# Second layernorm statistics for batches 0 to 2: sums taken in the combine step on VectorE, centred squares on ScalarE, finish on GpSimd

A Trainium2 kernel in raw Bass, reviewed for correctness before it was run.

## The reference

~~~python
import numpy as np
import jax
import jax.numpy as jnp
def _softmax(x, axis=-1):
    return jax.nn.softmax(x, axis=axis)
def _gelu(x):
    return jax.nn.gelu(x, approximate=True)
def _silu(x):
    return jax.nn.silu(x)
def _sigmoid(x):
    return jax.nn.sigmoid(x)
def _layernorm(x, axis=-1, eps=1e-05):
    m = jnp.mean(x, axis=axis, keepdims=True)
    v = jnp.var(x, axis=axis, keepdims=True)
    return (x - m) / jnp.sqrt(v + eps)
def _scatter_add(tgt, idx, src, axis=0):
    return tgt.at[idx].add(src)
def _segment_sum(src, seg, n):
    return jax.ops.segment_sum(src, seg, n)
kernel_name = 'mk_seq_postln_d1_jaxref_r8_8e675a'
def setup_inputs(seed: int=0):
    np.random.seed(seed)
    _w = jnp.asarray
    def _L0_attn_setup():
        import jax, jax.numpy as jnp
        import numpy as np
        D_MODEL = 256
        N_HEADS = 16
        D_K = D_MODEL // N_HEADS
        EPS = 1e-06
        key = jax.random.key(seed)
        ks = jax.random.split(key, 9)
        s = 1.0 / np.sqrt(D_MODEL)
        return {'x': jax.random.normal(ks[0], (4, 512, D_MODEL), dtype=jnp.float32), 'Wq': jax.random.normal(ks[1], (D_MODEL, D_MODEL), dtype=jnp.float32) * s, 'bq': jnp.zeros((D_MODEL,), dtype=jnp.float32), 'Wk': jax.random.normal(ks[2], (D_MODEL, D_MODEL), dtype=jnp.float32) * s, 'bk': jnp.zeros((D_MODEL,), dtype=jnp.float32), 'Wv': jax.random.normal(ks[3], (D_MODEL, D_MODEL), dtype=jnp.float32) * s, 'bv': jnp.zeros((D_MODEL,), dtype=jnp.float32), 'Wo': jax.random.normal(ks[4], (D_MODEL, D_MODEL), dtype=jnp.float32) * s, 'bo': jnp.zeros((D_MODEL,), dtype=jnp.float32)}
    _L0_attn_in = _L0_attn_setup()
    def _L0_ffn_setup():
        import jax, jax.numpy as jnp
        import numpy as np
        H = 256
        E = 8
        TOPK = 2
        I_MOE = 128
        I_SH = 512
        def _silu_and_mul(gu):
            g, u = jnp.split(gu, 2, axis=-1)
            return jax.nn.silu(g) * u
        key = jax.random.key(seed)
        ks = jax.random.split(key, 6)
        s = lambda *sh: 1.0 / np.sqrt(sh[-2])
        hidden_states = jax.random.normal(ks[0], (2, 128, H), dtype=jnp.float32)
        w_gate = jax.random.normal(ks[1], (H, E), dtype=jnp.float32) * (1.0 / np.sqrt(H))
        w_gate_up = jax.random.normal(ks[2], (E, H, 2 * I_MOE), dtype=jnp.float32) * (1.0 / np.sqrt(H))
        w_down = jax.random.normal(ks[3], (E, I_MOE, H), dtype=jnp.float32) * (1.0 / np.sqrt(I_MOE))
        w_sh_gate_up = jax.random.normal(ks[4], (H, 2 * I_SH), dtype=jnp.float32) * (1.0 / np.sqrt(H))
        w_sh_down = jax.random.normal(ks[5], (I_SH, H), dtype=jnp.float32) * (1.0 / np.sqrt(I_SH))
        return {'hidden_states': hidden_states, 'w_gate': w_gate, 'w_gate_up': w_gate_up, 'w_down': w_down, 'w_sh_gate_up': w_sh_gate_up, 'w_sh_down': w_sh_down}
    _L0_ffn_in = _L0_ffn_setup()
    _d = {'L0_attn_x': _L0_attn_in['x'], 'L0_attn_Wq': _L0_attn_in['Wq'], 'L0_attn_bq': _L0_attn_in['bq'], 'L0_attn_Wk': _L0_attn_in['Wk'], 'L0_attn_bk': _L0_attn_in['bk'], 'L0_attn_Wv': _L0_attn_in['Wv'], 'L0_attn_bv': _L0_attn_in['bv'], 'L0_attn_Wo': _L0_attn_in['Wo'], 'L0_attn_bo': _L0_attn_in['bo'], 'L0_ffn_w_gate': _L0_ffn_in['w_gate'], 'L0_ffn_w_gate_up': _L0_ffn_in['w_gate_up'], 'L0_ffn_w_down': _L0_ffn_in['w_down'], 'L0_ffn_w_sh_gate_up': _L0_ffn_in['w_sh_gate_up'], 'L0_ffn_w_sh_down': _L0_ffn_in['w_sh_down']}
    _x0 = _d['L0_attn_x']
    _d['L0_attn_x'] = jax.random.normal(jax.random.fold_in(jax.random.key(seed), 1), (4, 512, 256), dtype=_x0.dtype)
    del _x0
    return _d
def reference(L0_attn_x, L0_attn_Wq, L0_attn_bq, L0_attn_Wk, L0_attn_bk, L0_attn_Wv, L0_attn_bv, L0_attn_Wo, L0_attn_bo, L0_ffn_w_gate, L0_ffn_w_gate_up, L0_ffn_w_down, L0_ffn_w_sh_gate_up, L0_ffn_w_sh_down):
    def _L0_attn_ref(x, Wq, bq, Wk, bk, Wv, bv, Wo, bo):
        import jax, jax.numpy as jnp
        import numpy as np
        D_MODEL = 256
        N_HEADS = 16
        D_K = D_MODEL // N_HEADS
        EPS = 1e-06
        b, n, _ = x.shape
        h, d = (N_HEADS, D_K)
        def proj(W, bias):
            y = jnp.einsum('bnm,dm->bnd', x, W) + bias
            return y.reshape(b, n, h, d).transpose(0, 2, 1, 3)
        Q = jax.nn.relu(proj(Wq, bq))
        K = jax.nn.relu(proj(Wk, bk))
        V = proj(Wv, bv)
        pos = jnp.arange(n, dtype=x.dtype)
        decay = jnp.exp(-pos / n)[None, None, :, None]
        Q = Q * decay
        K = K * decay
        KV = jnp.einsum('bhnd,bhne->bhde', K, V)
        Ksum = K.sum(axis=2)
        Z = 1.0 / (jnp.einsum('bhnd,bhd->bhn', Q, Ksum)[..., None] + EPS)
        out = jnp.einsum('bhnd,bhde->bhne', Q, KV) * Z
        out = out.transpose(0, 2, 1, 3).reshape(b, n, h * d)
        return jnp.einsum('bnm,dm->bnd', out, Wo) + bo
    def _L0_ffn_ref(hidden_states, w_gate, w_gate_up, w_down, w_sh_gate_up, w_sh_down):
        import jax, jax.numpy as jnp
        import numpy as np
        H = 256
        E = 8
        TOPK = 2
        I_MOE = 128
        I_SH = 512
        def _silu_and_mul(gu):
            g, u = jnp.split(gu, 2, axis=-1)
            return jax.nn.silu(g) * u
        orig_shape = hidden_states.shape
        x = hidden_states.reshape(-1, orig_shape[-1])
        router_logits = x @ w_gate
        probs = jax.nn.softmax(router_logits, axis=-1)
        topk_w, topk_ids = jax.lax.top_k(probs, TOPK)
        topk_w = topk_w / jnp.sum(topk_w, axis=-1, keepdims=True)
        combine = jnp.sum(topk_w[..., None] * jax.nn.one_hot(topk_ids, E, dtype=x.dtype), axis=1)
        gu = jnp.einsum('th,ehf->etf', x, w_gate_up)
        act = _silu_and_mul(gu)
        eo = jnp.einsum('eti,eih->eth', act, w_down)
        routed = jnp.einsum('te,eth->th', combine, eo)
        shared = _silu_and_mul(x @ w_sh_gate_up) @ w_sh_down
        return (routed + shared).reshape(orig_shape)
    x = L0_attn_x
    x = _layernorm(x + _L0_attn_ref(x, L0_attn_Wq, L0_attn_bq, L0_attn_Wk, L0_attn_bk, L0_attn_Wv, L0_attn_bv, L0_attn_Wo, L0_attn_bo), axis=-1)
    x = _layernorm(x + _L0_ffn_ref(x, L0_ffn_w_gate, L0_ffn_w_gate_up, L0_ffn_w_down, L0_ffn_w_sh_gate_up, L0_ffn_w_sh_down), axis=-1)
    return x
_drawn_inputs = setup_inputs
def setup_inputs(seed=0):
    import zlib
    import numpy as np
    out = dict(_drawn_inputs(seed))
    spreads = {'L0_attn_bq': (0.0, 0.339),
     'L0_attn_bk': (0.0, 0.394),
     'L0_attn_bv': (0.0, 0.1),
     'L0_attn_bo': (0.0, 0.1)}
    factors = {}
    for name, (base, spread) in spreads.items():
        noise = np.random.default_rng([zlib.crc32(name.encode()), seed]).standard_normal(out[name].shape)
        drawn = base * np.exp(spread * noise) if base else spread * noise
        out[name] = jnp.asarray(drawn.astype(out[name].dtype))
    for name, factor in factors.items():
        out[name] = (out[name] * factor).astype(out[name].dtype)
    return out
~~~

## The kernel before

This version passed the check below.

Parts that the change does not touch are left out, as marked.

~~~python
from contextlib import ExitStack
import numpy as np
import concourse.bass as bass
from concourse import mybir
F32 = mybir.dt.float32
F32R = mybir.dt.float32r
BF16 = mybir.dt.bfloat16
I32 = mybir.dt.int32
U32 = mybir.dt.uint32
ALU = mybir.AluOpType
ACT = mybir.ActivationFunctionType
AX = mybir.AxisListType
P = 128
NB, SEQ, D = 4, 512, 256
KD = D // P
NH, DH = 16, 16
HB = P // DH
NE, TOPK, IM, IS = 8, 2, 128, 512
CS = IS // P
TB = SEQ // P
T = NB * TB
TOK = NB * SEQ
NT = -(-((TOK * TOPK + NE * (P - 1)) // P) // 4) * 4
REG = TOK + P
SPARE = NE * REG
EPS_ATT, EPS_LN = 1e-6, 1e-5
AW = KD * 2 * D + KD * D + KD * D
WKV, WQ, WO = 0, KD * 2 * D, KD * 2 * D + KD * D
SH_GU = 0
SH_DN = SH_GU + KD * 2 * IS
EX = SH_DN + CS * D
EX_W = KD * 2 * IM + D
FW = EX + NE * EX_W
CHUNK = 512
NCH = FW // CHUNK
TAG = 2
HEAT = 12
DT = D + TAG + 1
UNIT = 2
EARLY_B = 3
LAST_ACT = 1
RING = 4
WORDS = NT // RING + 1
WORD_TILES = RING + 2
NTW = (WORDS + 1) * RING
E_BITS = (NE - 1).bit_length()
C_ID, C_BLK = 0, P
C_HEAD = C_BLK + P
C_DEC = C_HEAD + HB
C_EPS = C_DEC + TB
C_IOTA = C_EPS + TB
C_TRI = C_IOTA + NE
C_TILE = C_TRI + P
C_TOK = C_TILE + NTW
C_FILL = C_TOK + T
NC_ = C_FILL + TAG
RSQRT_MAGIC = 0x5F3759DF
def build(nc, xT, x, watt, batt, bq, wffn, wgate, consts, out):
    x_scat = nc.dram_tensor("x_slots", [SPARE + P, DT], F32).ap()
    y_scat = nc.dram_tensor("y_pairs", [2 * TOK, D], F32).ap()
    ctx = ExitStack()
    with ctx:
        def sb(name, shape, dt=F32):
            return ctx.enter_context(nc.sbuf_tensor(name, shape, dt))
        def sem(name):
            return ctx.enter_context(nc.semaphore(name))
# ... lines 67 to 71 left out
        b_row = sb("b_row", [P, 3 * D], F32R)
        bq_sb = sb("bq_sb", [P, KD])
        wg_sb = sb("wg_sb", [P, KD, NE])
        wa_hi = sb("wa_hi", [P, AW], F32R)
        wa_lo = sb("wa_lo", [P, AW], F32R)
        wf_hi = sb("wf_hi", [P, FW], F32R)
        wf_lo = sb("wf_lo", [P, FW], F32R)
        stage = sb("stage", [P, 2, CHUNK])
        xt_raw = sb("xt_raw", [P, 2, KD, SEQ])
        xt_hi = sb("xt_hi", [P, 2, KD, SEQ], F32R)
        xt_lo = sb("xt_lo", [P, 2, KD, SEQ], F32R)
        x1 = sb("x1", [P, T, DT])
        wa_raw = x1[:, T // 2:, :].rearrange("p t d -> p (t d)")[:, 0:AW]
        k_sb = sb("k_sb", [P, TB, D])
        v_sb = sb("v_sb", [P, TB, KD, P + 1])
        q_t = sb("q_t", [P, KD, SEQ])
        kvm = sb("kvm", [P, KD, P + HB])
        z = sb("z", [P, 2, KD, HB])
        o_sb = sb("o_sb", [P, TB, DT])
        ot_hi = sb("ot_hi", [P, KD, SEQ], F32R)
        ot_lo = sb("ot_lo", [P, KD, SEQ], F32R)
        x1_t = sb("x1_t", [P, KD, SEQ])
        x1t_hi = sb("x1t_hi", [P, NB, KD, SEQ], F32R)
        x1t_lo = sb("x1t_lo", [P, NB, KD, SEQ], F32R)
        warm = sb("warm", [P, 2])
        stat = sb("stat", [P, TB, 6])
        mv = sb("mv", [P, NB, TB, 2])
        nw = sb("nw", [P, NB, 4, TB])
        logit = sb("logit", [P, T, NE])
        top_v = sb("top_v", [P, T, 8])
        top_i = sb("top_i", [P, T, 8], U32)
        ix_f = sb("ix_f", [P, T, TOPK])
        hot = sb("hot", [P, TOPK, T * NE])
        hot_m = sb("hot_m", [P, T * NE], BF16)
        pos = sb("pos", [P, T * NE])
        slot = sb("slot", [P, TOPK, T], U32)
        gaps = sb("gaps", [P, 2, T])
        half = sb("half", [P, 1])
        ew = sb("ew", [P, RING])
        base = sb("base", [P, NB + 1, NE])
        pad_row = sb("pad_row", [P, NE], I32)
        row_f = sb("row_f", [P, 2, NTW])
        row_i = sb("row_i", [P, NTW], I32)
        cnt = sb("cnt", [P, 6, NE])
        cnt_i = sb("cnt_i", [P, 2, NE], I32)
        te_c, te_n = (k_sb[:, 2 * n:2 * n + 2, :].rearrange("p a d -> p (a d)")[:, 0:NTW * NE].rearrange(
            "p (t e) -> p t e", e=NE) for n in range(2))
        te_f = sb("te_f", [P, NTW])
        dst = sb("dst", [P, NT], U32)
        te_w = sb("te_w", [1, WORDS])
        te_i = sb("te_i", [1, WORDS], I32)
        b_raw = k_sb[:, 0:3, :].rearrange("p a d -> p (a d)")
        fill = sb("fill", [P, DT])
        sg, hf = xt_raw[:, 0], xt_raw[:, 1]
        hh_hi = xt_hi[:, :, :, :].rearrange("p a k n -> p (a k) n")
        hh_lo = xt_lo[:, :, :, :].rearrange("p a k n -> p (a k) n")
# ... lines 128 to 139 left out
        def homes(o):
            return o.rearrange("p (n i j d) -> p n i j d", n=1, i=UNIT, j=TOPK, d=D)
        def flat(o, dims):
            return o.rearrange(f"p {dims} -> p ({dims})")
# ... lines 144 to 147 left out
        n_pair = len(free)
        pair = [free[n % n_pair][:, 0] for n in range(T // UNIT)]
        ident = cst[:, C_ID:C_ID + P]
        blk = cst[:, C_BLK:C_BLK + P]
        headm = cst[:, C_HEAD:C_HEAD + HB]
        bank = [ctx.enter_context(nc.psum_tensor(f"bank{i}", [P, 512], F32)) for i in range(8)]
        lg_bank = bank[7][:, 0:TB * NE]
        def norm_work(n):
            return bank[n][:, 512 - 2 * TB:512].rearrange("p (n o t) -> p n o t", n=2, o=1)
        def shared_sum(b, t):
            return bank[((5, 6), (4, 7))[b % 2][t // 2]][:, (t % 2) * D:(t % 2 + 1) * D]
        def ranks_bank(b):
            return bank[4][:, 0:(TB + 1) * NE] if b >= NB - 2 else bank[7][:, 2 * TB * NE:2 * TB * NE + (TB + 1) * NE]
        def x1t_bank(b, m):
            return bank[5 + m if b >= NB - 2 else m]
        names = """
            heat_ready b_cleared ones_ready bf_ready bias_in bias_ready cst_in small_in
            watt_in0 watt_in0b watt_in1 watt_in2 kvw_split qw_split ow_split
            xt_half_in xt_in0 xt_in1 xhi_half_out xlo_half_out xhi_ready xlo_ready
            res_in0 res_in1 res_in2 res_in3 stage_in0 stage_in1 wf_split fill_made spare_in
            kv_mm kv_out q_mm q_out kvp_mm kvm_out num_mm o_out ot_mm ot_hi_out ot_lo_out
            y_mm r_out st_out mom_out nw_out nw_last_out x1_out
            x1t_mm x1f_out x1hi_out x1lo_out lg_mm lg_out
            hot_out gap_out tanh_out half_ready tags_out wtag_out rank_mm base_out slots_out te_out rows_out pads_out pads_in
            scattered0 scattered1 scattered2 scattered3
            sgu_mm sg_out sh_out shh_out shl_out sdn_mm sres_out
            dst_out xt_e_mm xe_hi_out xe_lo_out egu_mm eg_out eh_out
            eht_mm he_hi_out he_lo_out ey_mm ey_out
            sub_out acc_out bn_out ln_out ln_last_out fin_out fin_last_out stored
            dve_chain pool_chain""".split()
        S = {n: sem(n) for n in names}
        xg_in = [sem(f"xg_in{u}") for u in range(RING)]
        ey_st = [sem(f"ey_st{u}") for u in range(RING)]
        pair_in = [sem(f"pair_in{n}") for n in range(T // UNIT)]
        xt_in = [S["xt_in0"], S["xt_in1"]]
        stage_in = [S["stage_in0"], S["stage_in1"]]
        def rstd(v, link, h, fused, work=None):
            va, y, t, m = (nw[:, h, n, :] for n in range(4))
            if work is not None:
                va, t = (work[:, n] for n in range(2))
            link(v.tensor_scalar(va, mv[:, h, :, 1], EPS_LN, None, ALU.add))
            link(v.tensor_scalar(y.bitcast(I32), va.bitcast(I32), -0.5, float(RSQRT_MAGIC), ALU.mult, ALU.add))
            for _ in range(3):
                link(v.tensor_tensor(t, va, y, ALU.mult))
                if fused:
                    link(v.scalar_tensor_tensor(t, t, -0.5, y, ALU.mult, ALU.mult))
                    link(v.scalar_tensor_tensor(y, t, 1.5, y, ALU.add, ALU.mult))
                else:
                    link(v.tensor_tensor(t, t, y, ALU.mult))
                    link(v.tensor_scalar(t, t, -0.5, 1.5, ALU.mult, ALU.add))
                    link(v.tensor_tensor(y, t, y, ALU.mult))
            if fused:
                return v.scalar_tensor_tensor(m, mv[:, h, :, 0], -1.0, y, ALU.mult, ALU.mult)
            link(v.tensor_tensor(m, mv[:, h, :, 0], y, ALU.mult))
            return v.tensor_scalar(m, m, -1.0, None, ALU.mult)
        block = ctx.enter_context(nc.Block())
        @block.sync
        def _(sp):
            def load_xt(b):
                sp.dma_start(xt_raw[:, b % 2], xT[b].rearrange("p (k n) -> p k n", k=KD)).then_inc(xt_in[b % 2], 16)
            def load_res(b):
                sp.dma_start(x1[:, b * TB:(b + 1) * TB, 0:D], x[b].rearrange("(t p) d -> p t d", p=P)
                             ).then_inc(S[f"res_in{b}"], 16)
            for k in range(KD):
                w = slice(WKV + k * 2 * D, WKV + (k + 1) * 2 * D)
                sp.dma_start(wa_raw[:, w], watt[:, w]).then_inc(S["watt_in0" if k == 0 else "watt_in0b"], 16)
            sp.dma_start(cst[:, :], consts).then_inc(S["cst_in"], 16)
            sp.dma_start(wa_raw[:, WQ:WO], watt[:, WQ:WO]).then_inc(S["watt_in1"], 16)
# ... lines 216 to 253 left out
            for u in range(RING):
                sp.wait_ge(ey_st[u], 16 * (NT // RING))
            for n in range(T // UNIT):
                if n == 6:
                    sp.wait_ge(S["sdn_mm"], 4)
                rows = slice(2 * n * UNIT * P, 2 * (n + 1) * UNIT * P)
                sp.dma_start(pair[n].rearrange("p i j d -> p i (j d)"),
                             y_scat[rows, :].rearrange("(i p j) d -> p i (j d)", p=P, j=TOPK)).then_inc(pair_in[n], 16)
            for n in range(T // UNIT):
                done = (n + 1) * UNIT - (T - TB)
                if done <= 0:
                    sp.wait_ge(S["fin_out"], (n + 1) * UNIT)
                else:
                    sp.wait_ge(S["fin_last_out"], min(done, TB - LAST_ACT))
                    if done > TB - LAST_ACT:
                        sp.wait_ge(S["fin_out"], T - TB + done - (TB - LAST_ACT))
                b, t = divmod(n * UNIT, TB)
                sp.dma_start(out[b].rearrange("(t p) d -> p t d", p=P)[:, t:t + UNIT, :],
                             x1[:, n * UNIT:(n + 1) * UNIT, 0:D]).then_inc(S["stored"], 16)
            sp.wait_ge(S["stored"], 16 * (T // UNIT))
        @block.tensor
        def _(pe):
            mm = nc.tensor.matmul
            def split3(o, w_hi, w_lo, m_hi, m_lo, start, stop, **more):
                mm(o, w_hi, m_hi, start=start, stop=False, **more)
                mm(o, w_hi, m_lo, start=False, stop=False, **more)
                return mm(o, w_lo, m_hi, start=False, stop=stop, **more)
            def proj_kv(b, t):
                i = b * TB + t
# ... lines 283 to 290 left out
                for k in range(KD):
                    c = slice(t * P, (t + 1) * P)
                    w = slice(WKV + k * 2 * D, WKV + (k + 1) * 2 * D)
                    split3(o, xt_hi[:, b % 2, k, c], xt_lo[:, b % 2, k, c], wa_hi[:, w], wa_lo[:, w], k == 0, False)
                mm(o, one_f[:, :], b_row[:, 0:2 * D], start=False, stop=True).then_inc(S["kv_mm"], 1)
            def proj_q(b, ms=range(KD)):
                if b == 0:
                    pe.wait_ge(S["qw_split"], 2)
                for m in ms:
# ... lines 300 to 302 left out
                    for k in range(KD):
                        w = slice(WQ + k * D + m * P, WQ + k * D + (m + 1) * P)
                        last = split3(o, wa_hi[:, w], wa_lo[:, w], xt_hi[:, b % 2, k, :], xt_lo[:, b % 2, k, :],
                                      k == 0, k == KD - 1)
# ... lines 307 to 385 left out
            def ranks(b):
# ... lines 387 to 397 left out
                last.then_inc(S["rank_mm"], 1)
            def shared_gu(b, c, part=None):
                i = b * CS + c
                if c == 0:
# ... lines 402 to 430 left out
            def first_kv():
                pe.wait_ge(S["xt_half_in"], 16)
                for k in range(KD):
                    pe.wait_ge(S["watt_in0" if k == 0 else "watt_in0b"], 16)
                    for t in range(TB // 2):
                        mm(bank[t][:, :], xt_raw[:, 0, k, t * P:(t + 1) * P],
# ... lines 437 to 439 left out
                for t in range(TB // 2):
                    mm(bank[t][:, :], one_f[:, :], b_row[:, 0:2 * D], start=False, stop=True).then_inc(S["kv_mm"], 1)
            pe.wait_ge(S["heat_ready"], 1)
            for _ in range(HEAT):
# ... lines 444 to 567 left out
        def _(act):
            copy, activation = nc.scalar.copy, nc.scalar.activation
            HS = SEQ // 2
# ... lines 571 to 596 left out
            def q_out(b, ms=range(KD)):
                for m in ms:
                    act.wait_ge(S["q_mm"], KD * b + m + 1)
                    if b >= 1:
                        act.wait_ge(S["num_mm"], TB * b)
                    activation(q_t[:, m, :], bank[2 + m][:, :], ACT.Relu, bias=bq_sb[:, m:m + 1]).then_inc(S["q_out"], 1)
            def ot_hi_out(b):
                act.wait_ge(S["ot_mm"], b + 1)
# ... lines 605 to 627 left out
            def weight_tags(b):
                ts = slice(b * TB, (b + 1) * TB)
                act.wait_ge(S["gap_out"], b + 1)
                activation(gaps[:, 1, ts], gaps[:, 0, ts], ACT.Tanh, scale=0.5).then_inc(S["tanh_out"], 1)
                act.wait_ge(S["tanh_out"], b + 1)
                activation(x1[:, ts, DT - 1], gaps[:, 1, ts], ACT.Identity, scale=0.5, bias=half[:, 0:1]
                           ).then_inc(S["wtag_out"], 1)
            def shared_sg(b, c):
                i = b * CS + c
                act.wait_ge(S["sgu_mm"], i + 1)
                if i >= 2:
                    act.wait_ge(S["sh_out"], i - 1)
                activation(sg[:, i % 2, :], bank[2 * (i % 2)][:, :], ACT.Silu).then_inc(S["sg_out"], 1)
            def shared_hh(b, c):
                i = b * CS + c
# ... lines 643 to 718 left out
            def e_y(j, u, rounds):
                act.wait_ge(S["ey_mm"], j + 1)
                if rounds is not None:
                    act.wait_ge(ey_st[u], 16 * rounds)
                act.wait_ge(S["dst_out"], 2 * (j + 1))
                activation(ey[:, u, :], bank[5 + u % 2][:, 0:D], ACT.Identity, scale=ew[:, u:u + 1]
                           ).then_inc(S["ey_out"], 1)
            act.wait_ge(S["y_mm"], T)
# ... lines 727 to 740 left out
            e_h_hi(1, 1)
            e_y(0, 0, None)
            for s in range(2, 2 + RING - 1):
                e_x_hi(s + 2, (s + 2) % RING)
                e_silu(s + 1, (s + 1) % RING)
                e_h_hi(s, s % RING)
                e_y(s - 1, s - 1, None)
            with act.Fori(0, NT // RING - 2) as i:
                for v in range(RING):
                    s = i * RING + (v + RING + 1)
                    e_x_hi(s + 2, (v + 3) % RING)
                    e_silu(s + 1, (v + 2) % RING)
                    e_h_hi(s, (v + 1) % RING)
                    e_y(s - 1, v, i + 1)
            for s in range(NT - 3, NT + 1):
                if s + 2 < NT:
                    e_x_hi(s + 2, (s + 2) % RING)
                if s + 1 < NT:
                    e_silu(s + 1, (s + 1) % RING)
                if s < NT:
                    e_h_hi(s, s % RING)
                e_y(s - 1, (s - 1) % RING, (s - 1) // RING)
            def apply_norm(b, t):
                if b == NB - 1:
                    act.wait_ge(S["ln_last_out"], 1)
                else:
                    act.wait_ge(S["ln_out"], b + 1)
                r = x1[:, b * TB + t, 0:D]
                activation(r, r, ACT.Identity, scale=nw[:, b, 1, t:t + 1], bias=nw[:, b, 3, t:t + 1]
                           ).then_inc(S["fin_out"], 1)
            for c in (2, 3):
                shared_sg(3, c)
                shared_hh(3, c)
            for i in range(T - TB):
                apply_norm(i // TB, i % TB)
            for t in range(TB - LAST_ACT, TB):
                apply_norm(NB - 1, t)
        @block.vector
        def _(dve):
            v = nc.vector
            chain = [0]
            def link(*instructions):
                for ins in instructions:
                    chain[0] += 1
                    ins.then_inc(S["dve_chain"], 1)
                dve.wait_ge(S["dve_chain"], chain[0])
            def split_w(at, n):
                raw = wa_raw[:, at:at + n]
                link(v.tensor_copy(wa_hi[:, at:at + n], raw))
                return v.tensor_tensor(wa_lo[:, at:at + n], raw, wa_hi[:, at:at + n].bitcast(F32), ALU.subtract)
            v.memset(heat[:, :], 0.0).then_inc(S["heat_ready"], 1)
            v.memset(half[:, :], -0.5).then_inc(S["half_ready"], 1)
            v.memset(warm[:, :], 0.0).then_inc(S["b_cleared"], 1)
            v.memset(b_raw[:, :], 0.0).then_inc(S["b_cleared"], 1)
            v.memset(v_sb[:, :, :, P:P + 1], 1.0)
            link(v.memset(one_f[:, :].bitcast(F32), 0.0))
            link(v.memset(one_f[0:1, :].bitcast(F32), 1.0))
            v.memset(one_f[32:33, :].bitcast(F32), 1.0).then_inc(S["ones_ready"], 1)
            v.memset(ones[:, :], 1.0).then_inc(S["ones_ready"], 1)
            def split_first_x_lo(h, made, done):
                dve.wait_ge(made, 1)
                n = slice(h * SEQ // 2, (h + 1) * SEQ // 2)
                v.tensor_tensor(xt_lo[:, 0, :, n], xt_raw[:, 0, :, n], xt_hi[:, 0, :, n].bitcast(F32), ALU.subtract
                                ).then_inc(done, 1)
# ... lines 805 to 822 left out
            v.memset(cnt[:, 1, :], 1.0)
            link(v.tensor_scalar(base[:, 0, :], cst[:, C_IOTA:C_IOTA + NE], float(REG), None, ALU.mult))
            def kvm_out(b):
                dve.wait_ge(S["kvp_mm"], b + 1)
                if b >= 1:
                    dve.wait_ge(S["num_mm"], TB * b)
                for m in range(KD):
                    o = bank[4][:, m * (P + 1):(m + 1) * (P + 1)]
                    v.tensor_tensor(kvm[:, m, 0:P], o[:, 0:P], blk, ALU.mult)
                    last = v.tensor_tensor(kvm[:, m, P:P + HB], o[:, P:P + 1].broadcast_to([P, HB]), headm, ALU.mult)
                last.then_inc(S["kvm_out"], 1)
            def o_out(b, t):
                dve.wait_ge(S["num_mm"], TB * b + t + 1)
                o = bank[5 + t % 2][:, 0:KD * (P + HB)].rearrange("p (k n) -> p k n", k=KD)
                zt = z[:, t % 2]
                link(v.tensor_scalar(zt, o[:, :, P:P + HB], cst[:, C_EPS + t:C_EPS + t + 1], None, ALU.add))
                link(v.reciprocal(zt, zt))
                if t == 0 and b >= 1:
                    dve.wait_ge(S["ot_mm"], b)
                for m in range(KD):
                    last = v.tensor_tensor(
                        o_sb[:, t, m * P:(m + 1) * P].rearrange("p (h e) -> p h e", h=HB),
                        o[:, m, 0:P].rearrange("p (h e) -> p h e", h=HB),
                        zt[:, m, :].unsqueeze(2).broadcast_to([P, HB, DH]), ALU.mult)
                last.then_inc(S["o_out"], 1)
            def ot_lo_out(b):
# ... lines 849 to 854 left out
            def moments(b):
                dve.wait_ge(S[f"res_in{b}"], 16)
                def stats(t):
                    dve.wait_ge(S["r_out"], TB * b + t + 1)
                    v.bn_stats(stat[:, t, :], x1[:, b * TB + t, 0:D]).then_inc(S["st_out"], 1)
                for t in range(TB):
                    dve.wait_ge(S["y_mm"], TB * b + t + 1)
                    r = x1[:, b * TB + t, 0:D]
                    v.tensor_tensor(r, bank[5 + t % 2][:, 0:D], r, ALU.add).then_inc(S["r_out"], 1)
                    if t >= 1:
                        stats(t - 1)
                stats(TB - 1)
                dve.wait_ge(S["st_out"], TB * (b + 1))
                for t in range(TB):
                    v.bn_aggr(mv[:, b, t, :], stat[:, t, :]).then_inc(S["mom_out"], 1)
            def x1_norm(b):
                dve.wait_ge(S["mom_out"], TB * (b + 1))
                rstd(v, link, slice(b, b + 1), fused=True, work=norm_work(4 if b < NB - 1 else 5)).then_inc(S["nw_last_out" if b == NB - 1 else "nw_out"], 1)
            def top_two(b):
                dve.wait_ge(S["lg_mm"], b + 1)
                ts = slice(b * TB, (b + 1) * TB)
                v.tensor_copy(logit[:, ts, :], lg_bank.rearrange("p (t e) -> p t e", t=TB)
                              ).then_inc(S["lg_out"], 1)
# ... lines 878 to 883 left out
                link(v.tensor_copy(ix_f[:, ts, :], top_i[:, ts, 0:TOPK]))
                es = slice(b * TB * NE, (b + 1) * TB * NE)
                iota = cst[:, C_IOTA:C_IOTA + NE].unsqueeze(1).broadcast_to([P, TB, NE])
                for j in range(TOPK):
                    last = v.tensor_tensor(hot[:, j, es].rearrange("p (t e) -> p t e", t=TB), iota,
                                           ix_f[:, ts, j:j + 1].broadcast_to([P, TB, NE]), ALU.is_equal)
                link(last)
                v.tensor_tensor(hot_m[:, es], hot[:, 0, es], hot[:, 1, es], ALU.add).then_inc(S["hot_out"], 1)
                v.tensor_copy(x1[:, ts, D], cst[:, C_TOK + b * TB:C_TOK + (b + 1) * TB]).then_inc(S["tags_out"], 1)
                v.tensor_copy(x1[:, ts, D + 1], ix_f[:, ts, 0]).then_inc(S["tags_out"], 1)
            def last_x1_lo():
                dve.wait_ge(S["x1hi_out"], KD * NB)
# ... lines 896 to 912 left out
            def shared_out(b):
                for t in range(TB):
# ... lines 915 to 919 left out
                    if b >= EARLY_B:
                        dve.wait_ge(S["acc_out"], b * TB + t + 1)
                    v.tensor_tensor(r, shared_sum(b, t), r, ALU.add
                                    ).then_inc(S["sres_out"], 1)
# ... lines 924 to 954 left out
            def tile_rows():
# ... lines 956 to 958 left out
                link(v.scalar_tensor_tensor(row_f[:, 0, :], row_f[:, 0, :], float(P), row_f[:, 1, :], ALU.mult, ALU.add),
                     v.tensor_scalar(te_f[:, :], te_f[:, :], float(NE - 1), None, ALU.min))
                v.tensor_scalar(row_i[:, :], row_f[:, 0, :], float(SPARE), None, ALU.min).then_inc(S["rows_out"], 1)
            def tile_words():
                def column(n):
                    return te_f[0:1, :].rearrange("p (q w) -> p q w", w=RING)[:, n // RING:n // RING + WORDS, n % RING]
                link(v.tensor_copy(te_w[:, :], column(WORD_TILES - 1)))
                for n in reversed(range(WORD_TILES - 1)):
                    word = te_w if n else te_i
                    ins = v.scalar_tensor_tensor(word[:, :], te_w[:, :], float(1 << E_BITS), column(n), ALU.mult, ALU.add)
                    if n:
                        link(ins)
# ... lines 971 to 1031 left out
            def e_x_lo(j, u):
                dve.wait_ge(S["xe_hi_out"], j + 1)
                v.scalar_tensor_tensor(dst[:, bass.ds(j, 1)], xg[:, u, D + 1:D + 2], te_f[:, bass.ds(j + (RING - 1), 1)],
                                       xg[:, u, D:D + 1], ALU.not_equal, ALU.add).then_inc(S["dst_out"], 1)
                v.scalar_tensor_tensor(ew[:, u:u + 1], xg[:, u, D + 1:D + 2], te_f[:, bass.ds(j + (RING - 1), 1)],
                                       xg[:, u, D + 2:DT], ALU.is_equal, ALU.add).then_inc(S["dst_out"], 1)
                v.tensor_tensor(xe_lo[:, u % 2, :, :],
                                bank[(4, 7)[u % 2]][:, 0:KD * P].rearrange("p (k n) -> p k n", k=KD),
                                xe_hi[:, u % 2, :, :].bitcast(F32), ALU.subtract).then_inc(S["xe_lo_out"], 1)
            def e_h(j, u):
                dve.wait_ge(S["eg_out"], j + 1)
                v.tensor_tensor(eh[:, u % 2, :], bank[u % 2][:, IM:2 * IM], eg[:, u % 2, :], ALU.mult
                                ).then_inc(S["eh_out"], 1)
            def e_h_lo(j, u):
# ... lines 1046 to 1053 left out
            e_h(0, 0)
            e_x_lo(2, 2)
            e_h(1, 1)
            e_h_lo(0, 0)
            e_x_lo(3, 3)
            e_h(2, 2)
            e_h_lo(1, 1)
            with dve.Fori(0, NT // RING - 1) as i:
                for w in range(RING):
                    s = i * RING + (w + 2)
                    e_x_lo(s + 2, w)
                    e_h(s + 1, (w + 3) % RING)
                    e_h_lo(s, (w + 2) % RING)
            e_h(NT - 1, (NT - 1) % RING)
            for s in (NT - 2, NT - 1):
                e_h_lo(s, s % RING)
            def combine(n):
                dve.wait_ge(pair_in[n], 16)
                tiles = range(n * UNIT, (n + 1) * UNIT)
                for i in tiles:
                    r = x1[:, i, 0:D]
                    if i < EARLY_B * TB:
                        dve.wait_ge(S["sres_out"], i + 1)
                    v.tensor_tensor(r, r, pair[n][:, i % UNIT, 1, :], ALU.subtract).then_inc(S["sub_out"], 1)
                for i in tiles:
                    dve.wait_ge(S["sub_out"], i + 1)
                    r = x1[:, i, 0:D]
                    v.tensor_tensor(r, pair[n][:, i % UNIT, 0, :], r, ALU.add).then_inc(S["acc_out"], 1)
            def last_moments(b):
                for t in range(TB):
                    dve.wait_ge(S["acc_out"], b * TB + t + 1)
                    dve.wait_ge(S["sres_out"], b * TB + t + 1)
                    last = v.bn_stats(stat[:, t, :], x1[:, b * TB + t, 0:D])
                link(last)
                for t in range(TB):
                    v.bn_aggr(mv[:, b, t, :], stat[:, t, :]).then_inc(S["bn_out"], 1)
            def apply_norm(b, t):
                r = x1[:, b * TB + t, 0:D]
                v.tensor_scalar(r, r, nw[:, b, 1, t:t + 1], nw[:, b, 3, t:t + 1], ALU.mult, ALU.add
                                ).then_inc(S["fin_last_out"], 1)
            for c in (2, 3):
                shared_h(3, c)
                shared_lo(3, c)
            combine(0)
            combine(1)
            last_moments(0)
            shared_out(1)
            combine(2)
            combine(3)
            last_moments(1)
            shared_out(2)
            combine(4)
            combine(5)
            last_moments(2)
            combine(6)
            combine(7)
            shared_out(3)
            last_moments(3)
            dve.wait_ge(S["bn_out"], T)
            rstd(v, link, slice(NB - 1, NB), fused=True, work=norm_work(1)).then_inc(S["ln_last_out"], 1)
            dve.wait_ge(S["ln_last_out"], 1)
            for t in range(TB - LAST_ACT):
                apply_norm(NB - 1, t)
        @block.gpsimd
        def _(pool):
            g = nc.gpsimd
            g.memset(fill[:, 0:D], 0.0).then_inc(S["pool_chain"], 1)
            g.memset(fill[:, D + TAG:DT], 0.0).then_inc(S["pool_chain"], 1)
            pool.wait_ge(S["cst_in"], 16)
            g.tensor_copy(fill[:, D:D + TAG], cst[:, C_FILL:C_FILL + TAG]).then_inc(S["pool_chain"], 1)
            pool.wait_ge(S["pool_chain"], 3)
            pool.sem_inc(S["fill_made"], 1)
            chain = [3]
            def link(ins):
                chain[0] += 1
                ins.then_inc(S["pool_chain"], 1)
                pool.wait_ge(S["pool_chain"], chain[0])
            def split_x_lo(b):
                pool.wait_ge(S["xhi_ready"], b + 1)
                for k in range(KD):
                    last = g.tensor_tensor(xt_lo[:, b % 2, k, :], xt_raw[:, b % 2, k, :],
                                           xt_hi[:, b % 2, k, :].bitcast(F32), ALU.subtract)
                last.then_inc(S["xlo_ready"], 1)
            def split_chunk(i):
                pool.wait_ge(stage_in[i % 2], 16 * (i // 2 + 1))
                c = slice(i * CHUNK, (i + 1) * CHUNK)
                g.tensor_copy(wf_hi[:, c], stage[:, i % 2, :]).then_inc(S["wf_split"], 1)
                pool.wait_ge(S["wf_split"], 2 * i + 1)
                g.tensor_tensor(wf_lo[:, c], stage[:, i % 2, :], wf_hi[:, c].bitcast(F32), ALU.subtract
                                ).then_inc(S["wf_split"], 1)
            def x1_lo(b):
                pool.wait_ge(S["x1hi_out"], KD * (b + 1))
                for m in range(KD):
                    g.tensor_tensor(x1t_lo[:, b, m, :], x1_t[:, m, :], x1t_hi[:, b, m, :].bitcast(F32),
                                    ALU.subtract).then_inc(S["x1lo_out"], 1)
            def scatter(b):
                pool.wait_ge(S["slots_out"], b + 1)
                pool.wait_ge(S["tags_out"], 2 * (b + 1))
                pool.wait_ge(S["wtag_out"], b + 1)
                pool.wait_ge(S["x1_out"], TB * (b + 1))
                for t in range(b * TB, (b + 1) * TB):
                    for j in range(TOPK):
                        pool.indirect_dma_start(out=x_scat,
                                                out_offset=bass.IndirectOffsetOnAxis(ap=slot[:, j, t:t + 1], axis=0),
                                                in_=x1[:, t, :], in_offset=None).then_inc(S[f"scattered{b}"], 16)
            pool.wait_ge(S["kvw_split"], KD)
            split_chunk(0)
            split_chunk(1)
# ... lines 1162 to 1165 left out
            for i in range(6, 9):
                split_chunk(i)
            pool.wait_ge(S["nw_out"], 1)
            for i in range(9, 14):
                split_chunk(i)
            split_x_lo(3)
            x1_lo(0)
            pool.wait_ge(S["nw_out"], 2)
            for i in range(14, 16):
                split_chunk(i)
            pool.wait_ge(S["hot_out"], 1)
            for i in range(16, NCH):
                split_chunk(i)
            x1_lo(1)
            scatter(0)
            x1_lo(2)
            scatter(1)
            scatter(2)
            scatter(3)
            def send(j, u):
                pool.wait_ge(S["ey_out"], j + 1)
                pool.wait_ge(S["dst_out"], 2 * (j + 1))
                pool.indirect_dma_start(out=y_scat, out_offset=bass.IndirectOffsetOnAxis(ap=dst[:, j:j + 1], axis=0),
                                        in_=ey[:, u, :], in_offset=None,
                                        bounds_check=2 * TOK - 1, oob_is_err=False).then_inc(ey_st[u], 16)
            for j in range(NT):
                send(j, j % RING)
            for b in range(NB - 1):
                pool.wait_ge(S["bn_out"], (b + 1) * TB)
                rstd(g, link, slice(b, b + 1), fused=False).then_inc(S["ln_out"], 1)
def constants():
    p = np.arange(P)
    c = np.zeros((P, NC_), np.float32)
    c[:, C_ID:C_ID + P] = np.eye(P)
    c[:, C_BLK:C_BLK + P] = p[:, None] // DH == p[None, :] // DH
    c[:, C_HEAD:C_HEAD + HB] = p[:, None] // DH == np.arange(HB)[None, :]
    decay = np.exp(-(np.arange(TB)[None, :] * P + p[:, None]).astype(np.float32) / np.float32(SEQ))
    c[:, C_DEC:C_DEC + TB] = decay
    c[:, C_EPS:C_EPS + TB] = np.float32(EPS_ATT) / decay
    c[:, C_IOTA:C_IOTA + NE] = np.arange(NE)
    c[:, C_TRI:C_TRI + P] = p[:, None] < p[None, :]
    c[:, C_TILE:C_TILE + NTW] = np.arange(NTW) - (RING - 1)
    c[:, C_TOK:C_TOK + T] = 2 * (np.arange(T)[None, :] * P + p[:, None])
    c[:, C_FILL:C_FILL + TAG] = np.stack([2 * (TOK + p), -np.ones(P)], axis=1)
    return c
def rows(w):
    return w.reshape(-1, P, w.shape[-1]).transpose(1, 0, 2).reshape(P, -1)
def kernel(**inputs):
    import concourse.bacc as bacc
    from concourse.bass_utils import run_bass_kernel_spmd
    a = {n.replace("L0_", ""): np.asarray(v) for n, v in inputs.items()}
    x = a["attn_x"]
    wkv = np.concatenate([a["attn_Wk"].T, a["attn_Wv"].T], axis=1)
    gu, dn = a["ffn_w_gate_up"], a["ffn_w_down"]
    arrays = {
        "xT": np.stack([rows(x[b].T) for b in range(NB)]),
        "x": x,
        "watt": np.concatenate([rows(wkv), rows(a["attn_Wq"].T), rows(a["attn_Wo"].T)], axis=1),
        "batt": np.concatenate([a["attn_bk"], a["attn_bv"], a["attn_bo"]])[None, :],
        "bq": rows(a["attn_bq"][:, None]),
        "wffn": np.concatenate([rows(a["ffn_w_sh_gate_up"]), rows(a["ffn_w_sh_down"])]
                               + [rows(w[e]) for e in range(NE) for w in (gu, dn)], axis=1),
# ... lines 1228 to 1230 left out
    arrays = {n: np.ascontiguousarray(v) for n, v in arrays.items()}
    nc = bacc.Bacc("TRN2", target_bir_lowering=False, num_devices=1)
    aps = [nc.dram_tensor(f"in_{n}", v.shape, mybir.dt.from_np(v.dtype), kind="ExternalInput").ap()
           for n, v in arrays.items()]
    out = nc.dram_tensor("out_0", [NB, SEQ, D], F32, kind="ExternalOutput").ap()
# ... lines 1236 to 1239 left out
~~~

## The change

The change takes the `bn_stats`/`bn_aggr` passes of the final layernorm off VectorE for the first three batches. The last add of `combine` becomes a `scalar_tensor_tensor` that also emits a row sum, `means` scales the sums by 1/D, and ScalarE, idle at that point, squares x minus mean with an accumulator output. GpSimd then forms the reciprocal root from the sum of squares as before. The last batch keeps its old path, and ScalarE interleaves the new passes with the normalisations.

~~~diff
--- before.py
+++ after.py
@@ -95,8 +95,10 @@
         x1t_lo = sb("x1t_lo", [P, NB, KD, SEQ], F32R)
         warm = sb("warm", [P, 2])
         stat = sb("stat", [P, TB, 6])
         mv = sb("mv", [P, NB, TB, 2])
+        sums = sb("sums", [P, NB - 1, TB])
+        sq = sb("sq", [P, NB - 1, TB])
         nw = sb("nw", [P, NB, 4, TB])
         logit = sb("logit", [P, T, NE])
         top_v = sb("top_v", [P, T, 8])
         top_i = sb("top_i", [P, T, 8], U32)
@@ -172,21 +174,24 @@
             scattered0 scattered1 scattered2 scattered3
             sgu_mm sg_out sh_out shh_out shl_out sdn_mm sres_out
             dst_out xt_e_mm xe_hi_out xe_lo_out egu_mm eg_out eh_out
             eht_mm he_hi_out he_lo_out ey_mm ey_out
-            sub_out acc_out bn_out ln_out ln_last_out fin_out fin_last_out stored
+            sub_out acc_out mean_out sq_out bn_out ln_out ln_last_out fin_out fin_last_out stored
             dve_chain pool_chain""".split()
         S = {n: sem(n) for n in names}
         xg_in = [sem(f"xg_in{u}") for u in range(RING)]
         ey_st = [sem(f"ey_st{u}") for u in range(RING)]
         pair_in = [sem(f"pair_in{n}") for n in range(T // UNIT)]
         xt_in = [S["xt_in0"], S["xt_in1"]]
         stage_in = [S["stage_in0"], S["stage_in1"]]
-        def rstd(v, link, h, fused, work=None):
+        def rstd(v, link, h, fused, work=None, squares=None):
             va, y, t, m = (nw[:, h, n, :] for n in range(4))
             if work is not None:
                 va, t = (work[:, n] for n in range(2))
-            link(v.tensor_scalar(va, mv[:, h, :, 1], EPS_LN, None, ALU.add))
+            if squares is None:
+                link(v.tensor_scalar(va, mv[:, h, :, 1], EPS_LN, None, ALU.add))
+            else:
+                link(v.tensor_scalar(va, squares, 1.0 / D, EPS_LN, ALU.mult, ALU.add))
             link(v.tensor_scalar(y.bitcast(I32), va.bitcast(I32), -0.5, float(RSQRT_MAGIC), ALU.mult, ALU.add))
             for _ in range(3):
                 link(v.tensor_tensor(t, va, y, ALU.mult))
                 if fused:
@@ -767,13 +772,24 @@
                     act.wait_ge(S["ln_out"], b + 1)
                 r = x1[:, b * TB + t, 0:D]
                 activation(r, r, ACT.Identity, scale=nw[:, b, 1, t:t + 1], bias=nw[:, b, 3, t:t + 1]
                            ).then_inc(S["fin_out"], 1)
+            def squares(b):
+                act.wait_ge(S["mean_out"], b + 1)
+                for t in range(TB):
+                    activation(sg[:, 0, 0:D], x1[:, b * TB + t, 0:D], ACT.Square, scale=-1.0, bias=mv[:, b, t, 0:1],
+                               accum_out=sq[:, b, t:t + 1]).then_inc(S["sq_out"], 1)
             for c in (2, 3):
                 shared_sg(3, c)
                 shared_hh(3, c)
-            for i in range(T - TB):
-                apply_norm(i // TB, i % TB)
+            squares(0)
+            squares(1)
+            for t in range(TB):
+                apply_norm(0, t)
+            squares(2)
+            for b in (1, 2):
+                for t in range(TB):
+                    apply_norm(b, t)
             for t in range(TB - LAST_ACT, TB):
                 apply_norm(NB - 1, t)
         @block.vector
         def _(dve):
@@ -1077,9 +1093,16 @@
                     v.tensor_tensor(r, r, pair[n][:, i % UNIT, 1, :], ALU.subtract).then_inc(S["sub_out"], 1)
                 for i in tiles:
                     dve.wait_ge(S["sub_out"], i + 1)
                     r = x1[:, i, 0:D]
-                    v.tensor_tensor(r, pair[n][:, i % UNIT, 0, :], r, ALU.add).then_inc(S["acc_out"], 1)
+                    if i < EARLY_B * TB:
+                        v.scalar_tensor_tensor(r, pair[n][:, i % UNIT, 0, :], 1.0, r, ALU.mult, ALU.add,
+                                               accum_out=sums[:, i // TB, i % TB:i % TB + 1]).then_inc(S["acc_out"], 1)
+                    else:
+                        v.tensor_tensor(r, pair[n][:, i % UNIT, 0, :], r, ALU.add).then_inc(S["acc_out"], 1)
+            def means(b):
+                dve.wait_ge(S["acc_out"], (b + 1) * TB)
+                v.tensor_scalar(mv[:, b, :, 0], sums[:, b, :], 1.0 / D, None, ALU.mult).then_inc(S["mean_out"], 1)
             def last_moments(b):
                 for t in range(TB):
                     dve.wait_ge(S["acc_out"], b * TB + t + 1)
                     dve.wait_ge(S["sres_out"], b * TB + t + 1)
@@ -1095,22 +1118,22 @@
                 shared_h(3, c)
                 shared_lo(3, c)
             combine(0)
             combine(1)
-            last_moments(0)
+            means(0)
             shared_out(1)
             combine(2)
             combine(3)
-            last_moments(1)
+            means(1)
             shared_out(2)
             combine(4)
             combine(5)
-            last_moments(2)
+            means(2)
             combine(6)
             combine(7)
             shared_out(3)
             last_moments(3)
-            dve.wait_ge(S["bn_out"], T)
+            dve.wait_ge(S["bn_out"], TB)
             rstd(v, link, slice(NB - 1, NB), fused=True, work=norm_work(1)).then_inc(S["ln_last_out"], 1)
             dve.wait_ge(S["ln_last_out"], 1)
             for t in range(TB - LAST_ACT):
                 apply_norm(NB - 1, t)
@@ -1190,10 +1213,10 @@
                                         bounds_check=2 * TOK - 1, oob_is_err=False).then_inc(ey_st[u], 16)
             for j in range(NT):
                 send(j, j % RING)
             for b in range(NB - 1):
-                pool.wait_ge(S["bn_out"], (b + 1) * TB)
-                rstd(g, link, slice(b, b + 1), fused=False).then_inc(S["ln_out"], 1)
+                pool.wait_ge(S["sq_out"], (b + 1) * TB)
+                rstd(g, link, slice(b, b + 1), fused=False, squares=sq[:, b:b + 1, :]).then_inc(S["ln_out"], 1)
 def constants():
     p = np.arange(P)
     c = np.zeros((P, NC_), np.float32)
     c[:, C_ID:C_ID + P] = np.eye(P)
~~~

## The check

The check is the build for the chip, then a run in the instruction-level simulator with its race detector on. The run must end, and the outputs must be finite and agree with the reference within bounds. The ways it can end:

A. it passes
B. a data race: two accesses to the same memory (SBUF, PSUM or DRAM) that nothing orders, a PSUM bank conflict among them
C. a semaphore race: a wait that different increments can meet, or an increment or clear that is not ordered with a wait and can change what the wait sees
D. deadlock or hang: instructions wait on each other for ever, whether the build finds the cycle, the simulator stops, or the run times out
E. NaN or inf turns up in an output or on the way
F. wrong values: finite, but they differ from the reference by more than the check allows
G. a read of memory that was never written or still holds another tile's data, or an access out of bounds
H. the build refuses the kernel: no space, an operand or instruction that the hardware rules do not allow, or a check of the builder such as low-precision accumulation
I. the chip stops the program with an error

## The review, before the run

**Row sums.** For tiles below `EARLY_B * TB` = 12, `combine` first waits `sres_out` at i+1 and subtracts one pair row. It then waits `sub_out` at i+1 and adds the other. The shared FFN term is therefore already in `r`, and the accumulated add writes the final value. `op0` is mult by 1.0 and `op1` is add, so value and sum are both right. Each tile has its own column, `sums[:, i // TB, i % TB:i % TB + 1]`. Tiles 12 to 15 still need `shared_out(3)` afterwards, and they keep the plain add and `last_moments(3)`.

**Means.** `means(b)` waits `acc_out` at 4, 8, 12, the counts after `combine(1)`, `(3)`, `(5)`. That closes the same-engine read of `sums`. It writes `mv[:, b, :, 0]`, `[P, 4]` from `[P, 4]`. The first layernorm's readers of `mv` finished long before.

**Squares.** ScalarE waits `mean_out` at b+1. VectorE raises it after its `acc_out` wait, so x1 and the bias are both ordered. `scale=-1.0` with bias mean gives (mean − x)², and the accumulator fills separate `sq` columns. `sq_out` reaches 4, 8, 12 against the GpSimd waits `(b + 1) * TB`.

**GpSimd finish.** `sq[:, b:b + 1, :]` is `[P, 1, 4]`, as is `va`. 1/D then EPS_LN gives population variance plus eps, as the reference has. GpSimd's read of `mv` is ordered through `mean_out` and `sq_out`.

**Overwriting x1.** `apply_norm(b, t)` writes in place what `squares(b)` read. It waits `ln_out`, which follows all four `sq_out` increments of that batch.

**Counts.** `bn_out` now comes only from `last_moments(3)`, four times, and the wait is `TB` = 4. `fin_out` still rises in batch order, 12 and then one more, so the store waits hold.

**Deadlock.** `squares(2)` stands before `apply_norm(1, ...)` and needs `combine(4)` and `combine(5)`. These need pair loads and `shared_out(2)`, and nothing visible there waits for a later ScalarE normalisation. All pair loads precede the store loop on the sync queue.

**Scratch output, the least trusted place.** All twelve squares write `sg[:, 0, 0:D]`, which is part of `xt_raw[:, 0]`.
- The last real use is i = 14. VectorE's `shared_h(3, 2)` reads it, and ScalarE's `shared_hh(3, 2)` consumes that result before `squares(0)`.
- The twelve writes overlap on one engine with no wait between those of a batch. Nothing reads them, and the Trainium skill's PSUM page describes the ScalarE queue as strict FIFO. The code does link overlapping memsets of `one_f`, so a strict detector remains possible.
- A pair home could also lie there, since `free` is not shown. Homes 6 and 7 wait for `sdn_mm` at 4. Eight homes of 1024 words match `x1t_hi` and `x1t_lo` in size. If `sg` were home 6 or 7, its DMA would collide with the squares.

**Space.** The two tensors add 12 words each per partition. The visible tensors total about 208 KB (51,990 words), with `cst`, `tri`, `heat`, `one_f` and `ones` still to add. The Trainium skill's SBUF page gives about 208 KiB (212,992 bytes) usable. It is tight, but 96 bytes probably fit. Two more semaphores, about 120 in all, are below the 256 on the core, of which some are reserved.

**Numerics.** Centred squares in fp32 over 256 elements do not cancel. `Square` is a cheap table function. Both accumulator outputs are expected to overwrite; an add onto unwritten `sums` or `sq` would be a read of memory that was never written.

Chances: A 0.71, B 0.15, C 0.01, D 0.02, E 0.01, F 0.03, G 0.02, H 0.04, I 0.01.

Forecast: A

## The result

The version failed with a data race.

~~~text
RaceCondition: Single-core race (core 0)
WRITE(xt_raw) without proper synchronization with prior op WRITE(xt_raw) which is Activation instruction #296, but this WRITE is only synchronized with Activation instructions through #295.
Prior Instruction I-4343 : ACT Activation wait:S[mean_out]>=1 out=[dt.float32@xt_raw_set:[[2048, 128], [1, 256]], dt.float32@sq_set:[[12, 128], [1, 1]]] in=[dt.float32@x1_set:[[4144, 128], [1, 256]], dt.float32@mv_set:[[32, 128], [1, 1]], -1, 0] func=ActivationFunctionType.Square  update:S[sq_out]++1
Current Instruction I-4344 : ACT Activation out=[dt.float32@xt_raw_set:[[2048, 128], [1, 256]], dt.float32@sq_set+1:[[12, 128], [1, 1]]] in=[dt.float32@x1_set+259:[[4144, 128], [1, 256]], dt.float32@mv_set+2:[[32, 128], [1, 1]], -1, 0] func=ActivationFunctionType.Square  update:S[sq_out]++1
~~~

## The repair

A later version passed the same check. Against the failing version:

~~~diff
--- before.py
+++ after.py
@@ -767,22 +767,26 @@
                 e_y(s - 1, (s - 1) % RING, (s - 1) // RING)
             def apply_norm(b, t):
                 if b == NB - 1:
                     act.wait_ge(S["ln_last_out"], 1)
                 else:
                     act.wait_ge(S["ln_out"], b + 1)
                 r = x1[:, b * TB + t, 0:D]
                 activation(r, r, ACT.Identity, scale=nw[:, b, 1, t:t + 1], bias=nw[:, b, 3, t:t + 1]
                            ).then_inc(S["fin_out"], 1)
+            waste = [h[:, i, n * D:(n + 1) * D] for h in (sg, hf) for i in range(2) for n in range(SEQ // D)]
             def squares(b):
                 act.wait_ge(S["mean_out"], b + 1)
                 for t in range(TB):
-                    activation(sg[:, 0, 0:D], x1[:, b * TB + t, 0:D], ACT.Square, scale=-1.0, bias=mv[:, b, t, 0:1],
+                    n = b * TB + t
+                    if n >= len(waste):
+                        act.wait_ge(S["sq_out"], n - len(waste) + 1)
+                    activation(waste[n % len(waste)], x1[:, n, 0:D], ACT.Square, scale=-1.0, bias=mv[:, b, t, 0:1],
                                accum_out=sq[:, b, t:t + 1]).then_inc(S["sq_out"], 1)
             for c in (2, 3):
                 shared_sg(3, c)
                 shared_hh(3, c)
             squares(0)
             squares(1)
             for t in range(TB):
                 apply_norm(0, t)
             squares(2)
~~~

## Which parts matter

Each of these was run through the same check:

- only the part of the repair at lines 776 to 776 (from `def squares(b):`) of the failing version: failed with a data race, as before

## Why

**The fault.** `squares(b)` gives every one of its ScalarE instructions the same throwaway output:

`activation(sg[:, 0, 0:D], x1[:, b * TB + t, 0:D], ACT.Square, ...`

Only the accumulator column `sq[:, b, t:t + 1]` is wanted. The full-width result is still a write of 256 words per partition into `xt_raw`, because `sg` is `xt_raw[:, 0]`. The one wait in the function, `act.wait_ge(S["mean_out"], b + 1)`, stands before the loop over t and counts a VectorE event. Each instruction increments `sq_out`, but ScalarE never waits on `sq_out`. Nothing therefore tells the detector that one square has finished before the next writes the same words.

**How the message arises.** The two instructions can be counted out from their operands.
- I-4343 carries `wait:S[mean_out]>=1`, writes `sq_set` at offset 0 and reads `x1_set` at offset 0. It is b = 0, t = 0.
- I-4344 writes `sq_set+1`, reads `x1_set+259` and takes its bias from `mv_set+2`. DT is 256 + 2 + 1 = 259, so it is b = 0, t = 1.

Both list `xt_raw_set:[[2048, 128], [1, 256]]` as output with no offset. I-4344 has no wait printed. The detector finds it synchronised with ScalarE only through #295, while the earlier write is #296. That is a write-after-write race between neighbours on one engine. The `sq` columns differ and take no part.

The same gap stands before t = 2 and t = 3. It also stands between `squares(0)` and `squares(1)`, since `mean_out` at 2 orders VectorE's work and not ScalarE's earlier squares. The run stopped at the first pair.

**The repair.** It has three working pieces:
- `waste = [...]` lists 2 × 2 × (512 // 256) = 8 disjoint blocks of 256 words over `sg` and `hf`.
- The activation now writes `waste[n % len(waste)]` with n = b * TB + t. Trips 0 to 7, which are `squares(0)` and `squares(1)`, no longer overlap each other.
- For n = 8 to 11, `act.wait_ge(S["sq_out"], n - len(waste) + 1)` waits for 1 to 4 before blocks 0 to 3 are used again.

The run of a part settles one point. The `waste` list alone, with the activation unchanged, failed as before, so defining the blocks does nothing until the output is moved to them. The change of output to `waste[n % len(waste)]` removes the reported pair by making the two writes disjoint.

The new wait cannot bear on that pair, because it starts at n = 8. Even for n = 8 to 11 an order can already be traced. `squares(2)` comes after `apply_norm(0, t)`, which waits for `ln_out` at 1. GpSimd raises `ln_out` only after `pool.wait_ge(S["sq_out"], (b + 1) * TB)`, which is 4 for b = 0. Whether the detector would accept that chain without the wait is not run. Writing x1 as `x1[:, n, 0:D]` is only a renaming.

For trips 0 to 7 the repair removes the overlap itself and is not a mere annotation; trips 8 to 11 reuse blocks 0 to 3 in order. Keeping the single block and waiting for `sq_out` at n before every square with n ≥ 1 should also order the writes, at the cost of serialising them; not run.

Since the repaired version passed with nothing else altered, the means, the accumulator outputs, the new counts and the space for `sums` and `sq` are not at fault.

## On a chip

Probably no harm to the outputs: in the code shown nothing reads the overwritten words, so whichever square lands last, the result is discarded and each sum goes to its own `sq` column. The Trainium skill's "PSUM — Partial Sum Buffer" page also calls the ScalarE queue strict FIFO. This rests on the code and that page; no chip run is shown.

## The review in hindsight

The review found the right place and named it as least trusted: "All twelve squares write `sg[:, 0, 0:D]`" with "no wait between those of a batch". It then played the point down with "Nothing reads them" and an appeal to the strict FIFO queue; it allowed that "a strict detector remains possible" but gave B only 0.15. That step answered whether the chip would compute a wrong value. The check asks whether two accesses to the same memory are ordered, and a discarded write is still an access.

It leaned towards ScalarE's program order counting as ordering. The kernel points the other way on that very engine, for a read after a write: `weight_tags` puts `act.wait_ge(S["tanh_out"], b + 1)` between two consecutive ScalarE activations that share `gaps`. The linked, overlapping memsets of `one_f`, which the review did notice, point the same way for write after write on VectorE. With that convention applied, `sq_out` incremented but never awaited by ScalarE would have made the forecast B.

The review also limited the gap to "those of a batch"; the `mean_out` wait leaves `squares(0)` and `squares(1)` unordered as well. Its checks of counts, reuse of x1 and numerics hold up against the passing repair.

## What to carry to other kernels

When an instruction is issued only for its accumulator, its full-width output is still a write, and a shared dump buffer needs an order between its writers or a separate block for each. Two writes to the same words that follow each other on ScalarE with no wait between them did not count as ordered for this race detector, even though nothing reads the data. For every destination that ScalarE or VectorE rewrites in a loop, look for a wait or an explicit drain from which the earlier writer's completion follows; a wait on another engine's progress need not cover it. Allocating spare blocks does not help until the instruction writes to them.
